# A change to a kernel

A Trainium2 kernel in raw Bass. Each change is traced through the code before it is run; then its result is given, and at the end why.

## The inputs

From the reference program:

~~~python
kernel_name = 'mk_adj_ffn_d1_adj_r2_300630'
_drawn_inputs = setup_inputs
def setup_inputs(seed: int=0):
    np.random.seed(seed)
    _w = jnp.asarray
    def _rec_inputs():
        import jax
        import jax.numpy as jnp
        _gk = jax.random.key(seed)
        x = -0.0002928 + 1 * jax.random.normal(jax.random.fold_in(_gk, 1), (64, 128, 128), jnp.float32)
        _a = jax.random.bernoulli(jax.random.fold_in(_gk, 2), 0.0625, (64, 128, 128))
        adj = _a.astype(jnp.int32)
        return (x, adj)
    x, adj = _rec_inputs()
    def _L0_gnn_setup():
        import jax, jax.numpy as jnp
        import numpy as np
        NEG_INF = -9000000000000000.0
        ALPHA = 0.2
        key = jax.random.key(seed)
        k1, k2, k3, k4 = jax.random.split(key, 4)
        B, N, Fin, Fout = (8, 1024, 128, 128)
        h = jax.random.normal(k1, (B, N, Fin), dtype=jnp.float32)
        adj = jax.random.randint(k2, (B, N, N), 0, 2, dtype=jnp.int32)
        W = jax.random.normal(k3, (Fin, Fout), dtype=jnp.float32) * 0.05
        a = jax.random.normal(k4, (2 * Fout, 1), dtype=jnp.float32) * 0.05
        return {'h': h, 'adj': adj, 'W': W, 'a': a}
    _L0_gnn_all = _L0_gnn_setup()
    _L0_gnn_in = {k: v for k, v in _L0_gnn_all.items() if k in ('W', 'a')}
    del _L0_gnn_all
    def _L0_ffn_setup():
        import jax, jax.numpy as jnp
        import numpy as np
        B, T, D, H, E = (16, 2048, 128, 256, 8)
        key = jax.random.key(seed)
        ks = jax.random.split(key, 5)
        x = jax.random.normal(ks[0], (B, T, D), dtype=jnp.float32)
        gate_w = jax.random.normal(ks[1], (D, E), dtype=jnp.float32) * 0.02
        gate_b = jnp.zeros((E,), dtype=jnp.float32)
        W1 = jax.random.normal(ks[2], (E, D, H), dtype=jnp.float32) * 0.02
        b1 = jnp.zeros((E, H), dtype=jnp.float32)
        W2 = jax.random.normal(ks[3], (E, H, D), dtype=jnp.float32) * 0.02
        b2 = jnp.zeros((E, D), dtype=jnp.float32)
        return {'x': x, 'gate_w': gate_w, 'gate_b': gate_b, 'W1': W1, 'b1': b1, 'W2': W2, 'b2': b2}
    _L0_ffn_all = _L0_ffn_setup()
    _L0_ffn_in = {k: v for k, v in _L0_ffn_all.items() if k in ('gate_w', 'gate_b', 'W1', 'b1', 'W2', 'b2')}
    del _L0_ffn_all
    return {'x': x, 'adj': adj, 'L0_gnn_W': _L0_gnn_in['W'], 'L0_gnn_a': _L0_gnn_in['a'], 'L0_ffn_gate_w': _L0_ffn_in['gate_w'], 'L0_ffn_gate_b': _L0_ffn_in['gate_b'], 'L0_ffn_W1': _L0_ffn_in['W1'], 'L0_ffn_b1': _L0_ffn_in['b1'], 'L0_ffn_W2': _L0_ffn_in['W2'], 'L0_ffn_b2': _L0_ffn_in['b2']}
def setup_inputs(seed=0):
    import zlib
    import numpy as np
    out = dict(_drawn_inputs(seed))
    spreads = {'L0_ffn_gate_b': (0.0, 0.49), 'L0_ffn_b1': (0.0, 0.8), 'L0_ffn_b2': (0.0, 0.365)}
    factors = {'L0_ffn_gate_w': 2.783, 'L0_ffn_W1': 6.515, 'L0_ffn_W2': 5.918}
    for name, (base, spread) in spreads.items():
        noise = np.random.default_rng([zlib.crc32(name.encode()), seed]).standard_normal(out[name].shape)
        drawn = base * np.exp(spread * noise) if base else spread * noise
        out[name] = jnp.asarray(drawn.astype(out[name].dtype))
    for name, factor in factors.items():
        out[name] = (out[name] * factor).astype(out[name].dtype)
    return out
~~~

## The kernel

This version passes the check below. Parts that the changes do not touch are left out, as marked.

~~~python
from contextlib import ExitStack
import concourse.bass as bass
from concourse import mybir
F32 = mybir.dt.float32
F32R = mybir.dt.float32r
BF16 = mybir.dt.bfloat16
I32 = mybir.dt.int32
ALU = mybir.AluOpType
ACT = mybir.ActivationFunctionType
AX_X = mybir.AxisListType.X
P = 128
GB = 8
E = 8
HC = 2
NC = E * (E - 1) // 2
REGION = 64 * P
NT = 64
NU = 2 * NT + NC - 1
LATE = NC
UP = 160
AHEAD = 6
WORDS = UP // 2
WE = P + 8 + 2 + 8
WK = P + 8 + 2
SHIFT, RSTD, CW, TOK = P, P + 1, P + 2, P + 2 + E
ROW = TOK + 1
ROW_STEP = 144
B1 = HC * P
W2C = B1 + HC
B2C = W2C + HC * P
WCOLS = B2C + P
XR = 24
WR = 8
HR = 4
XN = 4
ABSENT = -1000.0
XA = 4
XS = 6
TF = 128
FIELD = TF * E
WORD_MAX = ((E - 1) * TF + NT) * FIELD + NT * E + E - 1
HALF_MASK = -(2.0 ** 52)
SLOPE = 0.2
XB = 5
WB = 3
BOUNDED = "a word of the table holds two tiles (0 to 64) and two experts (0 to 7), a field each"
EPS = 1e-5
def build(nc, x, adj, W, a, gate_w, gate_b, W1, b1, W2, b2, out, sorted_rows):
    NG = x.shape[0] // GB
    N_GRAPHS = x.shape[0]
    x_v = x.rearrange("(i g) n d -> i n g d", g=GB)
    adj_v = adj.rearrange("(i g) n m -> i n g m", g=GB)
    out_v = out.rearrange("g n d -> (g n) d")
    with ExitStack() as ctx:
        def sb(name, shape, dt=F32):
            return ctx.enter_context(nc.sbuf_tensor(name, shape, dt))
        def sem(name):
            return ctx.enter_context(nc.semaphore(name))
        wh_ps = ctx.enter_context(nc.psum_tensor("wh_ps", [P, 3, 512], F32))
        at_ps = ctx.enter_context(nc.psum_tensor("at_ps", [P, 3, 512], F32))
        q_ps = ctx.enter_context(nc.psum_tensor("q_ps", [P, 1024], F32))
        ident = sb("ident", [P, P])
        mask_diag = sb("mask_diag", [P, P], BF16)
        mask_rows = sb("mask_rows", [32, P], BF16)
        ones_bf = sb("ones_bf", [P, 512], BF16)
        earlier = sb("earlier", [P, P], BF16)
        selector_raw = sb("selector_raw", [32, 2 * GB, P])
        selector = sb("selector", [32, 2 * GB, P], F32R)
        place_i = sb("place_i", [P, E], I32)
        place = sb("place", [P, E])
        class_i = sb("class_i", [P, NC], I32)
        class_no = sb("class_no", [P, NC])
        region_i = sb("region_i", [P, NC], I32)
        region = sb("region", [P, NC])
        first_i = sb("first_i", [P, NC], I32)
        pair = sb("pair", [P, 2, NC])
        expert_no = sb("expert_no", [P, E])
        member = sb("member", [P, 2, E, NC])
        lower = sb("lower", [P, E, E])
        slot_i = sb("slot_i", [P, NT], I32)
        slot_no = sb("slot_no", [P, NT])
        unit_i = sb("unit_i", [P, UP], I32)
        unit_no = sb("unit_no", [P, UP])
        value_cols = sb("value_cols", [P, 2, E + 1], BF16)
        part_i = sb("part_i", [P, 1], I32)
        part = sb("part", [P, 1])
        minus_half = sb("minus_half", [P, 2 * GB])
        half_col = sb("half_col", [P, 1])
        centre = sb("centre", [P, P])
        w_raw = sb("w_raw", [P, P])
        wT = sb("wT", [P, P])
        gate_raw = sb("gate_raw", [P, E])
        gate_a = sb("gate_a", [P, E + 2])
        w_ext = sb("w_ext", [P, WE])
        gb_row = sb("gb_row", [P, E])
        b1_rows = sb("b1_rows", [E * HC, P])
        b2_raw = sb("b2_raw", [65, E, P])
        b2_part = sb("b2_part", [65, E, P], BF16)
        b2_rest = sb("b2_rest", [65, E, P])
        experts = sb("experts", [P, E, WCOLS])
        unit_w = sb("unit_w", [P, WR, W2C])
        unit_x = sb("unit_x", [P, XS, P])
        xnT = sb("xnT", [P, NT + 1, P])
        xin = xnT[:, 1:1 + XB * GB, :].rearrange("n (b g) d -> n b g d", g=GB)
        adj_sb = sb("adj_sb", [P, 2, GB * P], I32)
        mask = sb("mask", [P, 2, GB * P], BF16)
        bn = sb("bn", [P, 2 * GB, 6])
        stat = sb("stat", [P, 6, 2 * GB])
        minus_mean = sb("minus_mean", [P, GB, 2])
        rstd = sb("rstd", [P, 2, 2 * GB])
        bn_start = sb("bn_start", [P, 4, GB, 6])
        stat_start = sb("stat_start", [P, 5, GB])
        rstd_start = sb("rstd_start", [P, 4, GB])
        xT = sb("xT", [P, GB, P])
        wh = sb("wh", [P, WB, GB, WK + 1])
        x_gate = sb("x_gate", [P, N_GRAPHS, E])
        s_cols = sb("s_cols", [P, 2, 2, GB], F32R)
        s_rows = sb("s_rows", [32, P], F32R)
        scores = sb("scores", [P, GB * P])
        lrelu = sb("lrelu", [P, GB * P])
        less_max = sb("less_max", [P, GB])
        probs = sb("probs", [P, GB, P])
        probsT = sb("probsT", [P, GB, P])
        rowinv = sb("rowinv", [P, GB])
        rows = sb("rows", [P, N_GRAPHS + 1, ROW_STEP])
        logits = sb("logits", [P, N_GRAPHS, E])
        r_exp = sb("r_exp", [P, GB, E])
        key = sb("key", [P, GB, E])
        top = sb("top", [P, GB, E])
        key2 = sb("key2", [P, GB, E])
        top2 = sb("top2", [P, GB, E])
        weight = sb("weight", [P, GB, E])
        small = sb("small", [P, 16, GB])
        chosen = sb("chosen", [P, GB + 1, NC], BF16)
        rank = sb("rank", [P, 2, GB + 1, NC])
        slot = sb("slot", [P, GB, NC])
        pos_f = sb("pos_f", [P, GB])
        pos = sb("pos", [P, N_GRAPHS], I32)
        count = sb("count", [P, NC])
        cum = sb("cum", [P, 2, NC])
        before = sb("before", [P, NC])
        skip = sb("skip", [P, NC])
        passed = sb("passed", [P, 16, NC])
        row_f = sb("row_f", [P, 16])
        row_of = sb("row_of", [P, NT], I32)
        bounds = sb("bounds", [P, 2])
        until = sb("until", [P, NC])
        here = sb("here", [P, NC])
        here_e = sb("here_e", [P, E, NC])
        used = sb("used", [P, E])
        used_before = sb("used_before", [P, E, E])
        place_in = sb("place_in", [P, E])
        used_total = sb("used_total", [P, 1], BF16)
        unit_at = sb("unit_at", [P, E])
        units = sb("units", [P, E, UP], BF16)
        odd_units = sb("odd_units", [1, WORDS])
        table = sb("table", [1, WORDS], I32)
        xn = sb("xn", [P, XN, P])
        hid = sb("hid", [P, HR, HC, P])
        consts = sem("consts")
        x_loaded = [sem(f"x_loaded{k}") for k in range(XB)]
        adj_loaded = [sem(f"adj_loaded{k}") for k in range(2)]
        gnn_loaded = sem("gnn_loaded")
        gb_loaded = sem("gb_loaded")
        experts_loaded = sem("experts_loaded")
        b2_loaded = sem("b2_loaded")
        centre_ready = sem("centre_ready")
        filled = sem("filled")
        setup_pe = sem("setup_pe")
        setup_act = sem("setup_act")
        b2_step = sem("b2_step")
        start_step = sem("start_step")
        ln_step = sem("ln_step")
        rstd_start_ready = sem("rstd_start_ready")
        rstd_ready = sem("rstd_ready")
        mask_ready = sem("mask_ready")
        xT_done = sem("xT_done")
        xT_ready = sem("xT_ready")
# ... lines 179 to 206 left out
        xn_ready = sem("xn_ready")
        xnT_done = sem("xnT_done")
        xnT_ready = sem("xnT_ready")
        unit_ready = sem("unit_ready")
        up_done = sem("up_done")
        hid_ready = sem("hid_ready")
        down_done = sem("down_done")
        o_added = sem("o_added")
        o_stored = sem("o_stored")
        LS = 4
        LN = 4
        RT = 20
        PL = 3
        def bank(ps, g):
            return ps[:, g // 3, :], g % 3
        def expert_in(word, k):
            return within(word >> 17 if k == 0 else word & (E - 1), E - 1)
        def tile_times(word, k, size):
            if k == 0:
                return within((word & ((TF - 1) * FIELD)) // 64 * (size * 64 // FIELD), NT * size)
            return within((word & ((TF - 1) * E)) * (size // E), NT * size)
        def of_unit(ps, n, width):
            return ps[:, n // 2 % 3, n % 2 * width:(n % 2 + 1) * width]
        def pair_end(n):
            return min(n // 2 * 2 + 2, NU)
        def within(value, most):
            return nc.s_assert_within(value, 0, most, skip_runtime_bounds_check_because=BOUNDED)
        block = ctx.enter_context(nc.Block())
        @block.sync
        def _(sp):
            def load_x(g):
                if g >= XB:
                    sp.wait_ge(x1_ready, g - XB + 1)
                sp.dma_start(xin[:, g % XB, :, :], x_v[g]).then_inc(x_loaded[g % XB], 16)
            def load_adj(g):
                if g >= 2:
                    sp.wait_ge(mask_ready, g - 1)
                sp.dma_start(adj_sb[:, g % 2, :].rearrange("n (g m) -> n g m", g=GB), adj_v[g])\
                    .then_inc(adj_loaded[g % 2], 16)
            load_x(0)
            sp.dma_start(w_raw[:, :], W).then_inc(gnn_loaded, 16)
            sp.dma_start(gate_raw[:, :], gate_w).then_inc(gnn_loaded, 16)
            sp.dma_start(gate_a[:, E:E + 1], a[0:P, :]).then_inc(gnn_loaded, 16)
            sp.dma_start(gate_a[:, E + 1:E + 2], a[P:2 * P, :]).then_inc(gnn_loaded, 16)
            sp.dma_start(b1_rows[:, :], b1.rearrange("e (c p) -> (e c) p", c=HC)).then_inc(gnn_loaded, 16)
            load_adj(0)
            load_x(1)
            load_adj(1)
            load_x(2)
            sp.dma_start(gb_row[:, :], gate_b.rearrange("(o e) -> o e", o=1).broadcast_to([P, E])).then_inc(gb_loaded, 16)
            sp.dma_start(experts[:, :, 0:B1], W1.rearrange("e d h -> d e h")).then_inc(experts_loaded, 16)
            w2_v = W2.rearrange("e (c p) d -> c p e d", c=HC)
            for c in range(HC):
                sp.dma_start(experts[:, :, W2C + c * P:W2C + (c + 1) * P], w2_v[c]).then_inc(experts_loaded, 16)
            b2_v = b2.rearrange("(o e) d -> o e d", o=1)
            sp.wait_ge(filled, 2)
            for k in range(3):
                sp.dma_start(b2_raw[32 * k:32 * k + 1, :, :], b2_v).then_inc(b2_loaded, 16)
            load_x(3)
            load_x(4)
            for g in range(2, NG):
                load_adj(g)
                if g + 3 < NG:
                    load_x(g + 3)
            sp.wait_ge(o_stored, 16 * NT)
        @block.gpsimd
        def _(pool):
            def rstd_of_start(g):
                pool.wait_ge(start_step, LS * g + LS)
                nc.gpsimd.tensor_tensor(rstd_start[:, g, :], stat_start[:, 4, :], minus_half[:, 0:GB], ALU.pow)\
                    .then_inc(rstd_start_ready, 1)
# ... lines 278 to 303 left out
            for hi in range(2, E + 1):
# ... lines 305 to 307 left out
                nc.gpsimd.memset(pair[:, 0, at:at + n], float(E - hi))
                nc.gpsimd.iota(class_i[:, at:at + n], pattern=[[1 if rising else -1, n]],
                               base=at if rising else at + n - 1, channel_multiplier=0)
                nc.gpsimd.iota(first_i[:, at:at + n], pattern=[[-1 if rising else 1, n]],
                               base=E - 1 if rising else E - n, channel_multiplier=0).then_inc(consts, 1)
            pool.wait_ge(consts, 13)
            nc.gpsimd.tensor_copy(place[:, :], place_i[:, :])
# ... lines 315 to 318 left out
            def sort_rows(first, last):
                for t in range(first, last):
                    nc.gpsimd.indirect_dma_start(
                        out=sorted_rows, out_offset=bass.IndirectOffsetOnAxis(ap=pos[:, t:t + 1], axis=0),
                        in_=rows[:, t + 1, 0:ROW], in_offset=None).then_inc(rows_sorted, 16)
            def rstd_of(i):
                w = GB if i + 4 >= NG else 2 * GB
                pool.wait_ge(ln_step, LN * i + LN)
                if i >= 2:
                    pool.wait_ge(wh_ready, min(i + 3, NG))
                nc.gpsimd.tensor_tensor(rstd[:, i % 2, 0:w], stat[:, 5, 0:w], minus_half[:, 0:w], ALU.pow)\
                    .then_inc(rstd_ready, 1)
# ... lines 331 to 350 left out
            def store_tile(q):
                pool.wait_ge(o_added, min(2 * q + LATE + 1, NU))
                nc.gpsimd.indirect_dma_start(
                    out=out_v, out_offset=bass.IndirectOffsetOnAxis(ap=rows[:, q + 1, TOK:TOK + 1].bitcast(I32), axis=0),
                    in_=rows[:, q + 1, 0:P], in_offset=None).then_inc(o_stored, 16)
# ... lines 356 to 358 left out
            for q in range(NT):
                load_tile(q)
                if q >= first_store and (q - first_store) % 2 == 1:
                    store_tile(stored)
                    stored += 1
# ... lines 364 to 366 left out
        def _(act):
            def make_mask(g):
                act.wait_ge(adj_loaded[g % 2], 16 * (g // 2) + 16)
                if g >= 2:
                    act.wait_ge(scores_done, 2 * (g - 1))
                nc.scalar.activation(mask[:, g % 2, :], adj_sb[:, g % 2, :], ACT.Sign, bias=half_col[:, :], scale=-1.0)\
                    .then_inc(mask_ready, 1)
            def copy_xT(g, h):
                act.wait_ge(xT_done, 2 * g + h + 1)
                if g >= 1:
                    act.wait_ge(wh_done, g)
                nc.scalar.activation(xT[:, 4 * h:4 * h + 4, :].rearrange("d g n -> d (g n)"), q_ps[:, h * 512:(h + 1) * 512],
                                     ACT.Copy).then_inc(xT_ready, 1)
            def copy_wh(g):
                act.wait_ge(wh_done, g + 1)
                if g < 4:
                    act.wait_ge(rstd_start_ready, g + 1)
                    by = rstd_start[:, g, :]
                else:
                    act.wait_ge(rstd_ready, g - 3)
                    by = rstd[:, g % 2, GB:2 * GB]
# ... lines 388 to 399 left out
            def copy_s(g):
                act.wait_ge(s_done, g + 1)
                if g >= 1:
                    act.wait_ge(scores_done, 2 * g)
                nc.scalar.activation(s_rows[:, :], q_ps[0:32, 0:P], ACT.Copy).then_inc(s_ready, 1)
            def copy_scores(g, h):
                act.wait_ge(scores_done, 2 * g + h + 1)
                if g >= 1:
                    act.wait_ge(lrelu_ready, 2 * (g - 1) + h + 1)
                nc.scalar.activation(scores[:, h * 512:(h + 1) * 512], q_ps[:, h * 512:(h + 1) * 512], ACT.Copy)\
                    .then_inc(scores_copied, 1)
# ... lines 411 to 420 left out
            def copy_probsT(g, h):
                act.wait_ge(probsT_done, 2 * g + h + 1)
                if g >= 1 and h == 0:
                    act.wait_ge(attn_done, 3 * g)
                nc.scalar.activation(probsT[:, 4 * h:4 * h + 4, :].rearrange("m g n -> m (g n)"),
                                     q_ps[:, h * 512:(h + 1) * 512], ACT.Copy).then_inc(probsT_ready, 1)
            def exp_router(g):
                act.wait_ge(router_step, RT * g + 5)
                nc.scalar.activation(r_exp[:, :, :], logits[:, g * GB:(g + 1) * GB, :], ACT.Exp).then_inc(router_exp, 1)
            def copy_rank(g):
                act.wait_ge(rank_done, g + 1)
                if g >= 2:
                    act.wait_ge(place_step, PL * (g - 1))
                nc.scalar.activation(rank[:, g % 2, :, :].rearrange("n g c -> n (g c)"), q_ps[:, 0:(GB + 1) * NC], ACT.Copy)\
                    .then_inc(rank_ready, 1)
# ... lines 436 to 455 left out
            for i in range(NG):
                if 1 <= i and i + 1 < NG:
                    copy_s(i + 1)
                exp(i)
                if 1 <= i and i + 1 < NG:
                    copy_scores(i + 1, 0)
                    copy_scores(i + 1, 1)
# ... lines 463 to 485 left out
            def gelu(n):
                act.wait_ge(up_done, pair_end(n))
                if n >= HR:
                    act.wait_ge(down_done, n - HR + 1)
                for c in range(HC):
                    last = nc.scalar.activation(hid[:, n % HR, c, :], of_unit(wh_ps, n, HC * P)[:, c * P:(c + 1) * P], ACT.Gelu,
                                                bias=unit_w[:, n % WR, B1 + c:B1 + c + 1])
                last.then_inc(hid_ready, 1)
            def normalise(q):
                act.wait_ge(tile_loaded[q % XR], 16 * (q // XR) + 16)
                if q >= XN:
                    act.wait_ge(xnT_done, q - XN + 1)
                t = rows[:, q + 1, :]
                nc.scalar.activation(xn[:, q % XN, :], t[:, 0:P], ACT.Identity, bias=t[:, SHIFT:SHIFT + 1],
                                     scale=t[:, RSTD:RSTD + 1]).then_inc(xn_ready, 1)
            def copy_xnT(q):
                act.wait_ge(xnT_done, q + 1)
                nc.scalar.activation(xnT[:, q + 1, :], q_ps[:, (q % 2) * 512:(q % 2) * 512 + P], ACT.Copy)\
                    .then_inc(xnT_ready, 1)
            for q in range(5):
                normalise(q)
                if q >= 2:
                    copy_xnT(q - 2)
            for n in range(NU):
                gelu(n)
                if n % 2 == 1:
# ... lines 512 to 516 left out
        def _(dve):
# ... lines 518 to 545 left out
            def leaky(g, h):
                cols = slice(h * 512, (h + 1) * 512)
                dve.wait_ge(scores_copied, 2 * g + h + 1)
                if g >= 1:
                    dve.wait_ge(exp_ready, 2 * (g - 1) + h + 1)
                nc.vector.scalar_tensor_tensor(out=lrelu[:, cols], in0=scores[:, cols], scalar=SLOPE, in1=scores[:, cols],
                                               op0=ALU.mult, op1=ALU.max).then_inc(lrelu_ready, 1)
            def row_max(g, h):
                dve.wait_ge(lrelu_ready, 2 * g + h + 1)
                nc.vector.tensor_reduce(less_max[:, 4 * h:4 * h + 4],
                                        lrelu[:, h * 512:(h + 1) * 512].rearrange("n (g m) -> n g m", g=4), AX_X, ALU.max,
                                        negate=True).then_inc(max_ready, 1)
            def softmax_shift(g):
                leaky(g, 0)
                leaky(g, 1)
                row_max(g, 0)
                row_max(g, 1)
            def row_sums(g, b):
                n = 3 if b < 2 else 2
                dve.wait_ge(attn_done, 3 * g + b + 1)
                nc.vector.reciprocal(rowinv[:, 3 * b:3 * b + n],
                                     at_ps[:, b, 0:n * (WK + 1)].rearrange("n (k c) -> n k c", k=n)[:, :, WK])\
                    .then_inc(rowinv_ready, 1)
# ... lines 569 to 586 left out
            def of_x1(i, k):
                if k == 0:
                    dve.wait_ge(x1_ready, i + 1)
                last = nc.vector.bn_stats(bn[:, k, :], rows[:, 1 + i * GB + k, 0:P])
                if k == GB - 1 and i + 4 >= NG:
                    last.then_inc(ln_step, 1)
            def of_x(i, k):
                g = i + 4
                if k == 0:
                    dve.wait_ge(x_loaded[g % XB], 16 * (g // XB) + 16)
                last = nc.vector.bn_stats(bn[:, GB + k, :], xin[:, g % XB, k, :])
                if k == GB - 1:
                    last.then_inc(ln_step, 1)
            def norms(i):
                w = GB if i + 4 >= NG else 2 * GB
                if i >= 1:
                    dve.wait_ge(rstd_ready, i)
# ... lines 604 to 619 left out
            def over_e(t):
                return t[:, :, None].broadcast_to([P, GB, E])
            def of(t, g):
                return t[:, g * GB:(g + 1) * GB]
            def step(g, n):
                dve.wait_ge(router_step, RT * g + n)
# ... lines 626 to 632 left out
            def gate_scale(g):
                step(g, 1)
                nc.vector.tensor_tensor(of(logits, g), of(logits, g), over_e(rstd[:, g % 2, 0:GB]), ALU.mult)\
                    .then_inc(router_step, 1)
            def gate_bias(g):
                step(g, 2)
                nc.vector.tensor_tensor(of(logits, g), of(logits, g), gb_row[:, None, :].broadcast_to([P, GB, E]), ALU.add)\
                    .then_inc(router_step, 1)
            def gate_max(g):
                step(g, 3)
                nc.vector.tensor_reduce(m1, of(logits, g), AX_X, ALU.max).then_inc(router_step, 1)
            def gate_shift(g):
                step(g, 4)
                nc.vector.tensor_tensor(of(logits, g), of(logits, g), over_e(m1), ALU.subtract).then_inc(router_step, 1)
            def first_keys(g):
                step(g, 5)
                nc.vector.scalar_tensor_tensor(out=kk, in0=of(logits, g), scalar=0.0, in1=places, op0=ALU.is_ge, op1=ALU.mult)\
                    .then_inc(router_step, 1)
            def first_place(g):
                step(g, 6)
                nc.vector.tensor_reduce(k1, kk, AX_X, ALU.max).then_inc(router_step, 1)
            def first_is(g):
                step(g, 7)
                nc.vector.tensor_tensor(tt, places, over_e(k1), ALU.is_equal).then_inc(router_step, 1)
            def exp_total(g):
                dve.wait_ge(router_exp, g + 1)
                nc.vector.tensor_reduce(total, ex, AX_X, ALU.add).then_inc(router_step, 1)
            def others(g):
                step(g, 9)
                nc.vector.scalar_tensor_tensor(out=kk, in0=tt, scalar=-2.0, in1=ex, op0=ALU.mult, op1=ALU.add)
                nc.vector.reciprocal(p1, total).then_inc(router_step, 1)
            def second_max(g):
                step(g, 10)
                nc.vector.tensor_reduce(e2, kk, AX_X, ALU.max).then_inc(router_step, 1)
            def second_is(g):
                step(g, 11)
                nc.vector.tensor_tensor(kk2, kk, over_e(e2), ALU.is_ge).then_inc(router_step, 1)
            def second_keys(g):
                step(g, 12)
                nc.vector.tensor_tensor(kk2, kk2, places, ALU.mult)
                nc.vector.tensor_tensor(ww, ex, over_e(p1), ALU.mult).then_inc(router_step, 1)
            def second_place(g):
                step(g, 13)
                nc.vector.tensor_reduce(k2, kk2, AX_X, ALU.max).then_inc(router_step, 1)
            def pair_order(g):
                step(g, 14)
                nc.vector.tensor_tensor(hi, k1, k2, ALU.max)
                nc.vector.tensor_tensor(lo, k1, k2, ALU.min)
                nc.vector.tensor_tensor(tt2, places, over_e(k2), ALU.is_equal).then_inc(router_step, 1)
            def pair_sides(g):
                step(g, 15)
                nc.vector.scalar_tensor_tensor(out=tri, in0=hi, scalar=-3.0, in1=hi, op0=ALU.add, op1=ALU.mult)
                nc.vector.tensor_tensor(tt2, tt2, tt, ALU.add).then_inc(router_step, 1)
            def pair_class(g):
                step(g, 16)
                nc.vector.scalar_tensor_tensor(out=cls, in0=tri, scalar=0.5, in1=lo, op0=ALU.mult, op1=ALU.add)\
                    .then_inc(router_step, 1)
                nc.vector.tensor_tensor(rows[:, 1 + g * GB:1 + (g + 1) * GB, CW:CW + E], tt2, ww, ALU.mult)\
                    .then_inc(router_step, 1)
            def pair_chosen(g):
                step(g, 18)
                nc.vector.tensor_tensor(chosen[:, 0:GB, :], class_no[:, None, :].broadcast_to([P, GB, NC]),
                                        cls[:, :, None].broadcast_to([P, GB, NC]), ALU.is_equal).then_inc(router_step, 2)
            def slots(g):
                dve.wait_ge(rank_ready, g + 1)
                nc.vector.tensor_tensor(slot[:, :, :], rank[:, g % 2, 0:GB, :], chosen[:, 0:GB, :], ALU.mult)\
                    .then_inc(place_step, 1)
            def sum_slots(g):
                dve.wait_ge(place_step, PL * g + 1)
                nc.vector.tensor_reduce(pos_f[:, :], slot[:, :, :], AX_X, ALU.add).then_inc(place_step, 1)
            def store_slots(g):
                dve.wait_ge(place_step, PL * g + 2)
                nc.vector.tensor_copy(pos[:, g * GB:(g + 1) * GB], pos_f[:, :]).then_inc(place_step, 1)
# ... lines 706 to 779 left out
            for i in range(NG):
                if i == 0:
                    for b in range(3):
                        row_sums(0, b)
                        for k in range(3 * b, min(3 * b + 3, GB)):
                            x1(0, k)
                    gates(0)
# ... lines 787 to 795 left out
                    split_s(2)
                else:
                    rows_and_first(i)
                    if i + 1 < NG:
# ... lines 800 to 810 left out
                    nc.vector.tensor_tensor(b2_rest[:, :, :], b2_raw[:, :, :], b2_part[:, :, :], ALU.subtract)\
                        .then_inc(b2_step, 1)
                    dve.wait_ge(b2_step, 3)
                    nc.vector.tensor_copy(b2_part[:, :, :], b2_rest[:, :, :]).then_inc(b2_step, 1)
                    dve.wait_ge(b2_step, 4)
                    nc.vector.tensor_copy(experts[32:33, :, B2C:WCOLS], b2_part[32:33, :, :])
                    nc.vector.tensor_tensor(b2_raw[:, :, :], b2_rest[:, :, :], b2_part[:, :, :], ALU.subtract)\
                        .then_inc(b2_step, 1)
                    dve.wait_ge(b2_step, 5)
                    nc.vector.tensor_copy(experts[64:65, :, B2C:WCOLS], b2_raw[64:65, :, :]).then_inc(b2_step, 1)
            slots(NG - 2)
            sum_slots(NG - 2)
            store_slots(NG - 2)
            gate_sum(NG - 1)
            gate_scale(NG - 1)
            gate_bias(NG - 1)
            gate_max(NG - 1)
            gate_shift(NG - 1)
            first_keys(NG - 1)
            first_place(NG - 1)
            first_is(NG - 1)
            exp_total(NG - 1)
            others(NG - 1)
            second_max(NG - 1)
            second_is(NG - 1)
            second_keys(NG - 1)
            second_place(NG - 1)
            pair_order(NG - 1)
            pair_sides(NG - 1)
            pair_class(NG - 1)
            pair_chosen(NG - 1)
            slots(NG - 1)
            sum_slots(NG - 1)
            store_slots(NG - 1)
            base = rank[:, (NG - 1) % 2, GB, :]
            def table_wait(n):
                dve.wait_ge(table_step, n)
            nc.vector.tensor_tensor(cum[:, 0, :], base, region[:, :], ALU.subtract)
            nc.vector.tensor_copy(slot_no[:, :], slot_i[:, :])
            nc.vector.tensor_copy(unit_no[:, :], unit_i[:, :])
            nc.vector.tensor_scalar(expert_no[:, :], place[:, :], -1.0, float(E), ALU.mult, ALU.add)
            nc.vector.tensor_scalar(value_cols[:, 0, E:E + 1], part[:, :], 1.0, None, ALU.add)
            nc.vector.tensor_scalar(value_cols[:, 1, E:E + 1], part[:, :], float(E), float(E), ALU.mult, ALU.add)
            nc.vector.tensor_scalar(bounds[:, 0:1], part[:, :], float(P), None, ALU.mult)
            nc.vector.tensor_scalar(bounds[:, 1:2], part[:, :], float(P), float(P), ALU.mult, ALU.add).then_inc(table_step, 1)
            table_wait(1)
            nc.vector.tensor_scalar(value_cols[:, 0, 0:E], expert_no[:, :], float(TF), None, ALU.mult)
            nc.vector.tensor_copy(value_cols[:, 1, 0:E], expert_no[:, :])
            nc.vector.tensor_tensor(lower[:, :, :], expert_no[:, None, :].broadcast_to([P, E, E]),
                                    expert_no[:, :, None].broadcast_to([P, E, E]), ALU.is_lt)
            for k in range(2):
                nc.vector.tensor_tensor(member[:, k, :, :], pair[:, None, k, :].broadcast_to([P, E, NC]),
                                        expert_no[:, :, None].broadcast_to([P, E, NC]), ALU.is_equal)
            nc.vector.tensor_scalar(skip[:, :], cum[:, 0, :], -1.0, float(REGION), ALU.mult, ALU.add).then_inc(table_step, 1)
            k = 0
            for step in (1, 2, 4, 8, 16):
                table_wait(2 + k)
                nc.vector.tensor_copy(cum[:, (k + 1) % 2, 0:step], cum[:, k % 2, 0:step])
                nc.vector.tensor_tensor(cum[:, (k + 1) % 2, step:NC], cum[:, k % 2, step:NC], cum[:, k % 2, 0:NC - step],
                                        ALU.add).then_inc(table_step, 1)
                k += 1
            after = cum[:, k % 2, :]
            table_wait(7)
            def find_rows(c):
                if c >= 1:
                    dve.wait_ge(rows_known, c)
                at = slot_no[:, 16 * c:16 * c + 16]
                nc.vector.tensor_tensor(passed[:, :, :], at[:, :, None].broadcast_to([P, 16, NC]),
                                        after[:, None, :].broadcast_to([P, 16, NC]), ALU.is_ge).then_inc(table_step, 1)
                table_wait(3 * c + 8)
                nc.vector.tensor_tensor(passed[:, :, :], passed[:, :, :], skip[:, None, :].broadcast_to([P, 16, NC]),
                                        ALU.mult).then_inc(table_step, 1)
                table_wait(3 * c + 9)
                nc.vector.tensor_reduce(row_f[:, :], passed[:, :, :], AX_X, ALU.add).then_inc(table_step, 1)
                table_wait(3 * c + 10)
                nc.vector.tensor_tensor(row_of[:, 16 * c:16 * c + 16], at, row_f[:, :], ALU.add).then_inc(rows_known, 1)
            for c in range(4):
                find_rows(c)
            nc.vector.tensor_tensor(before[:, :], after, skip[:, :], ALU.add)
            nc.vector.tensor_scalar(until[:, :], after, bounds[:, 1:2], None, ALU.min)
            nc.vector.tensor_tensor(member[:, 0, :, :], member[:, 0, :, :], member[:, 1, :, :], ALU.add)\
                .then_inc(table_step, 1)
            table_wait(20)
            nc.vector.tensor_scalar(before[:, :], before[:, :], -float(REGION), bounds[:, 0:1], ALU.add, ALU.max)\
                .then_inc(table_step, 1)
            table_wait(21)
            nc.vector.tensor_tensor(here[:, :], before[:, :], until[:, :], ALU.is_lt).then_inc(table_step, 1)
            table_wait(22)
            nc.vector.tensor_tensor(here_e[:, :, :], member[:, 0, :, :], here[:, None, :].broadcast_to([P, E, NC]), ALU.mult)\
                .then_inc(table_step, 1)
            table_wait(23)
            nc.vector.tensor_reduce(used[:, :], here_e[:, :, :], AX_X, ALU.max).then_inc(table_step, 1)
            table_wait(24)
            with nc.allow_low_precision("a count of experts, 8 at most"):
                nc.vector.tensor_reduce(used_total[:, :], used[:, :], AX_X, ALU.add).then_inc(table_step, 1)
            nc.vector.tensor_tensor(used_before[:, :, :], lower[:, :, :], used[:, None, :].broadcast_to([P, E, E]), ALU.mult)\
                .then_inc(table_step, 1)
            table_wait(26)
            nc.vector.tensor_reduce(place_in[:, :], used_before[:, :, :], AX_X, ALU.add).then_inc(table_step, 1)
            table_wait(27)
            nc.vector.scalar_tensor_tensor(out=place_in[:, :], in0=used[:, :], scalar=ABSENT, in1=place_in[:, :],
                                           op0=ALU.mult, op1=ALU.add).then_inc(table_step, 1)
            table_wait(28)
            dve.wait_ge(starts_done, 1)
            nc.vector.tensor_tensor(unit_at[:, :], place_in[:, :], wh_ps[:, 2, 0:1].broadcast_to([P, E]), ALU.add)\
                .then_inc(table_step, 1)
            table_wait(29)
            nc.vector.tensor_tensor(units[:, :, :], unit_no[:, None, :].broadcast_to([P, E, UP]),
                                    unit_at[:, :, None].broadcast_to([P, E, UP]), ALU.is_equal).then_inc(table_step, 1)
            dve.wait_ge(table_done, 1)
            nc.vector.tensor_copy(odd_units[0:1, :], wh_ps[0:1, 1, 0:WORDS]).then_inc(table_step, 1)
            table_wait(31)
            nc.vector.scalar_tensor_tensor(out=table[0:1, :], in0=wh_ps[0:1, 0, 0:WORDS], scalar=float(FIELD),
                                           in1=odd_units[0:1, :], op0=ALU.mult, op1=ALU.add).then_inc(table_ready, 1)
            rows_flat = rows[:, :, :].rearrange("n t w -> n (t w)")
            xnT_flat = xnT[:, :, :].rearrange("n t w -> n (t w)")
            def copy_weights(n, e):
                nc.vector.tensor_copy(unit_w[:, n % WR, :], experts[:, bass.ds(e, 1), 0:W2C]).then_inc(unit_ready, 1)
            def load_word(j):
                return nc.values_load(table[0:1, j:j + 1], engines=[mybir.EngineType.DVE], min_val=0, max_val=WORD_MAX,
                                      skip_runtime_bounds_check_because=BOUNDED)
            def copy_x(n, word):
                at = tile_times(word, n % 2, P)
                dve.wait_ge(xnT_ready, min(n // 2 + 1, NT))
                nc.vector.tensor_copy(unit_x[:, n % XS, :], xnT_flat[:, bass.ds(at, P)]).then_inc(unit_ready, 1)
            def combine(n, word):
                at = tile_times(word, n % 2, ROW_STEP)
                e = expert_in(word, n % 2)
                dve.wait_ge(down_done, pair_end(n))
                if n >= 1:
                    dve.wait_ge(o_added, n)
                o = rows_flat[:, bass.ds(at, P)]
                nc.vector.scalar_tensor_tensor(out=o, in0=of_unit(at_ps, n, P), scalar=rows_flat[:, bass.ds(at + e + CW, 1)],
                                               in1=o, op0=ALU.mult, op1=ALU.add).then_inc(o_added, 1)
            dve.wait_ge(table_ready, 1)
            dve.wait_ge(setup_act, 3)
            dve.wait_ge(experts_loaded, 48)
            words = [load_word(j) for j in range(AHEAD // 2 + 1)]
            for n in range(AHEAD):
                copy_weights(n, expert_in(words[n // 2], n % 2))
            for n in range(XA):
                copy_x(n, words[n // 2])
            for j in range((NU + 1) // 2):
                n = 2 * j
                for k in range(2):
                    if n + k + AHEAD < NU:
                        copy_weights(n + k + AHEAD, expert_in(words[j + AHEAD // 2], k))
                    if n + k + XA < NU:
                        copy_x(n + k + XA, words[j + XA // 2])
                if n + 2 + AHEAD < NU:
                    words.append(load_word(j + 1 + AHEAD // 2))
                for k in range(2):
                    if n + k < NU:
                        combine(n + k, words[j])
        @block.tensor
        def _(pe):
            def keep_busy(count):
                for _ in range(count):
                    nc.tensor.matmul(q_ps[:, 0:512], ones_bf[:, 0:P], ones_bf[:, :], start=True, stop=True)
            pe.wait_ge(filled, 1)
            keep_busy(10)
            pe.wait_ge(centre_ready, 1)
            pe.wait_ge(gnn_loaded, 80)
            nc.tensor.matmul(wh_ps[:, 0, 0:P], centre[:, :], w_raw[:, :], start=True, stop=True)
            nc.tensor.matmul(wh_ps[:, 0, P:2 * P], w_raw[:, :], centre[:, :], start=True, stop=True).then_inc(setup_pe, 1)
            nc.tensor.matmul(wh_ps[:, 0, 2 * P:2 * P + E], centre[:, :], gate_raw[:, :], start=True, stop=True)\
                .then_inc(setup_pe, 1)
            nc.tensor.transpose(wh_ps[:, 1, 16:16 + E * HC], b1_rows[:, :], ident[0:E * HC, 0:E * HC])
            pe.wait_ge(setup_act, 1)
            nc.tensor.matmul(wh_ps[:, 1, 0:E + 2], wT[:, :], gate_a[:, :], start=True, stop=True).then_inc(setup_pe, 1)
            def turn_x(g):
                pe.wait_ge(x_loaded[g % XB], 16 * (g // XB) + 16)
                for h in range(2):
                    if g == 1:
                        pe.wait_ge(scores_copied, 1 + h)
                    elif g == 2:
                        pe.wait_ge(scores_copied, 3 + h)
                    elif g == 3:
                        pe.wait_ge(xT_ready, 5 + h)
                    elif g >= 4:
                        pe.wait_ge(probsT_ready, 2 * (g - 3) + 1 + h)
                        if g >= 5 and h == 0:
                            pe.wait_ge(rank_ready, g - 4)
                    for k in range(4 * h, 4 * h + 4):
                        last = nc.tensor.transpose(q_ps[:, k * P:(k + 1) * P], xin[:, g % XB, k, :], ident[:, :])
                    last.then_inc(xT_done, 1)
            def project(g):
                if g >= 1:
                    pe.wait_ge(wh_ready, g)
                else:
                    pe.wait_ge(setup_act, 3)
                for k in range(GB):
                    if k % 4 == 0:
                        pe.wait_ge(xT_ready, 2 * g + 1 + k // 4)
                    dst, o = bank(wh_ps, k)
                    last = nc.tensor.matmul(dst[:, o * WE:(o + 1) * WE], xT[:, k, :], w_ext[:, :], start=True, stop=True)
                last.then_inc(wh_done, 1)
            def score(g):
                pe.wait_ge(split_step, 2 * g + 2)
                if g == 0:
                    pe.wait_ge(consts, 6)
                if g == 0:
                    pe.wait_ge(xT_ready, 2)
                elif g == 1:
                    pe.wait_ge(probsT_ready, 2)
                elif g + 1 < NG:
                    pe.wait_ge(xT_ready, 2 * (g + 2))
                else:
                    pe.wait_ge(probsT_ready, 2 * (g - 1))
                    pe.wait_ge(rank_ready, g - 3)
                nc.tensor.transpose(q_ps[0:32, 0:P], s_cols[:, :, :, :].bitcast(F32).rearrange("n h w g -> n (h w g)"),
                                    ident[:, :]).then_inc(s_done, 1)
                pe.wait_ge(s_ready, g + 1)
                pe.wait_ge(mask_ready, g + 1)
                for h in range(2):
                    cols = slice(h * 512, (h + 1) * 512)
                    nc.tensor.matmul(q_ps[:, cols], mask_rows[:, :], ones_bf[0:32, :], start=True, stop=False)
                    nc.tensor.matmul(q_ps[:, cols], mask_diag[:, :], mask[:, g % 2, cols], start=False, stop=False)
                    nc.tensor.matmul(q_ps[:, cols], s_rows[:, :],
                                     selector[:, h * 4:(h + 1) * 4, :].rearrange("k g m -> k (g m)"), start=False, stop=False)
                    for k in range(h * 4, (h + 1) * 4):
                        last = nc.tensor.matmul(q_ps[:, k * P:(k + 1) * P], selector[:, GB + k, :], s_rows[:, :],
                                                start=False, stop=(k % 4 == 3))
                    last.then_inc(scores_done, 1)
            def attend(g):
                for h in range(2):
                    pe.wait_ge(exp_ready, 2 * g + 1 + h)
                    if g == 0:
                        pe.wait_ge(xT_ready, 3 + h)
                    else:
                        pe.wait_ge(scores_copied, 2 * min(g + 1, NG - 1) + 1 + h)
                    for k in range(4 * h, 4 * h + 4):
                        last = nc.tensor.transpose(q_ps[:, k * P:(k + 1) * P], probs[:, k, :], ident[:, :])
                    last.then_inc(probsT_done, 1)
                if g >= 1:
                    pe.wait_ge(logits_ready, g)
                for h in range(2):
                    pe.wait_ge(probsT_ready, 2 * g + 1 + h)
                    for k in range(4 * h, 4 * h + 4):
                        dst, o = bank(at_ps, k)
                        last = nc.tensor.matmul(dst[:, o * (WK + 1):(o + 1) * (WK + 1)], probsT[:, k, :], wh[:, g % WB, k, :],
                                                start=True, stop=True)
                        if k in (2, 5, 7):
                            last.then_inc(attn_done, 1)
            def count_ranks(g):
                pe.wait_ge(router_step, RT * (g + 1))
                if g >= 1:
                    pe.wait_ge(rank_ready, g)
                start_at = region if g == 0 else rank[:, (g - 1) % 2, GB, :]
                flat = chosen[:, :, :].rearrange("n g c -> n (g c)")
                nc.tensor.matmul(q_ps[:, 0:(GB + 1) * NC], earlier[:, :], flat[:, :], start=True, stop=False)
                for s in range(1, GB + 1):
                    nc.tensor.matmul(q_ps[:, s * NC:(GB + 1) * NC], ones_bf[:, 0:P], flat[:, 0:(GB + 1 - s) * NC],
                                     start=False, stop=False)
                nc.tensor.matmul(q_ps[:, 0:(GB + 1) * NC].rearrange("n (g c) -> n g c", c=NC), ident[:, :],
                                 start_at[:, None, :].broadcast_to([P, GB + 1, NC]), start=False, stop=True)\
                    .then_inc(rank_done, 1)
            turn_x(0)
            project(0)
            keep_busy(8)
            score(0)
            turn_x(1)
            project(1)
            keep_busy(8)
            for i in range(NG):
                if 1 <= i and i + 1 < NG:
                    score(i + 1)
                attend(i)
                if i == 0:
                    score(1)
                    turn_x(2)
                    project(2)
                if i >= 2:
                    count_ranks(i - 2)
                if i + 3 < NG:
                    turn_x(i + 3)
                    project(i + 3)
            count_ranks(NG - 2)
            count_ranks(NG - 1)
            pe.wait_ge(table_step, 25)
            nc.tensor.matmul(wh_ps[:, 2, 0:1], earlier[:, :], used_total[:, :], start=True, stop=True).then_inc(starts_done, 1)
            pe.wait_ge(table_step, 30)
            for odd in range(2):
                for e in range(E):
                    nc.tensor.matmul(wh_ps[0:1, odd, 0:WORDS], value_cols[:, odd, E:E + 1], units[:, e, odd:UP:2], start=(e == 0),
                                     stop=False)
                for e in range(1, E):
                    last = nc.tensor.matmul(wh_ps[0:1, odd, 0:WORDS], value_cols[:, odd, e:e + 1], units[:, e, odd:UP:2],
                                            start=False, stop=(e == E - 1))
            last.then_inc(table_done, 1)
            experts_bf = experts[:, :, :].bitcast(BF16)
            def turn(q):
                pe.wait_ge(xn_ready, q + 1)
                if q >= 2:
                    pe.wait_ge(xnT_ready, q - 1)
                nc.tensor.transpose(q_ps[:, (q % 2) * 512:(q % 2) * 512 + P], xn[:, q % XN, :], ident[:, :]).then_inc(xnT_done, 1)
            def unit_copies(n):
                if n < XA:
                    return AHEAD + n + 1
                return n + 1 + min(n - XA + 1 + AHEAD, NU)
            def up(n):
                pe.wait_ge(unit_ready, unit_copies(n))
                if n >= 6:
                    pe.wait_ge(hid_ready, pair_end(n - 6))
                for c in range(HC):
                    last = nc.tensor.matmul(of_unit(wh_ps, n, HC * P)[:, c * P:(c + 1) * P], unit_w[:, n % WR, c * P:(c + 1) * P],
                                            unit_x[:, n % XS, :], start=True, stop=True)
                last.then_inc(up_done, 1)
            def load_word(j):
                return nc.values_load(table[0:1, j:j + 1], engines=[mybir.EngineType.PE], min_val=0, max_val=WORD_MAX,
                                      skip_runtime_bounds_check_because=BOUNDED)
            def down(n, word):
                e = expert_in(word, n % 2)
                pe.wait_ge(hid_ready, n + 1)
                if n == 0:
                    pe.wait_ge(b2_step, 6)
                    pe.wait_ge(experts_loaded, 48)
                if n >= 6:
                    pe.wait_ge(o_added, pair_end(n - 6))
                b2_rows = experts_bf[0:65, bass.ds(e, 1), 2 * B2C + 1:2 * WCOLS:2]
                nc.tensor.matmul(of_unit(at_ps, n, P), ones_bf[0:65, 0:P], b2_rows, start=True, stop=False)
                for c in range(HC):
                    last = nc.tensor.matmul(of_unit(at_ps, n, P), hid[:, n % HR, c, :],
                                            experts[:, bass.ds(e, 1), W2C + c * P:W2C + (c + 1) * P],
                                            start=False, stop=(c == HC - 1))
                last.then_inc(down_done, 1)
            for q in range(3):
                turn(q)
            pe.wait_ge(table_ready, 1)
            words = [load_word(j) for j in range(2)]
            up(0)
            up(1)
            for j in range((NU + 1) // 2):
                n = 2 * j
                if j + 3 < NT:
                    turn(j + 3)
                for k in range(2, 4):
                    if n + k < NU:
                        up(n + k)
                if n + 4 < NU:
                    words.append(load_word(j + 2))
                for k in range(2):
                    if n + k < NU:
                        down(n + k, words[j])
_INS = ["x", "adj", "L0_gnn_W", "L0_gnn_a", "L0_ffn_gate_w", "L0_ffn_gate_b", "L0_ffn_W1", "L0_ffn_b1", "L0_ffn_W2",
        "L0_ffn_b2"]
def kernel(**inputs):
    import numpy as np
    import concourse.bacc as bacc
    from concourse.bass_utils import run_bass_kernel_spmd
    nc = bacc.Bacc("TRN2", target_bir_lowering=False, num_devices=1)
    arrays, args = {}, []
    for name in _INS:
        v = np.ascontiguousarray(inputs[name])
        arrays[f"in_{name}"] = v
        args.append(nc.dram_tensor(f"in_{name}", v.shape, mybir.dt.from_np(v.dtype), kind="ExternalInput").ap())
    out = nc.dram_tensor("out_x", inputs["x"].shape, F32, kind="ExternalOutput").ap()
    sorted_rows = nc.dram_tensor("sorted_rows", (NC * REGION, ROW), F32, kind="Internal").ap()
    build(nc, *args, out, sorted_rows)
    r = run_bass_kernel_spmd(nc, [arrays], core_ids=[0])
    return r.results[0]["out_x"]
~~~

## The check

Each version is built for the chip and then run in the instruction-level simulator with its race detector on. The run must end, and the outputs must be finite and agree with the reference within bounds. A version can fail by a data race, a semaphore race, a deadlock, NaN or inf, wrong values, a read of memory that it has not written, or a refusal by the build. The simulator fills memory that was never written with NaN and refuses most reads of bytes that still belong to an earlier tile.

## Change 1, to the kernel above

~~~diff
--- before.py
+++ after.py
@@ -30,12 +30,11 @@
 B2C = W2C + HC * P
 WCOLS = B2C + P
 XR = 24
-WR = 8
+WR = 7
 HR = 4
 XN = 4
 ABSENT = -1000.0
-XA = 4
-XS = 6
+XS = 7
 TF = 128
 FIELD = TF * E
 WORD_MAX = ((E - 1) * TF + NT) * FIELD + NT * E + E - 1
@@ -948,20 +947,15 @@
             words = [load_word(j) for j in range(AHEAD // 2 + 1)]
             for n in range(AHEAD):
                 copy_weights(n, expert_in(words[n // 2], n % 2))
-            for n in range(XA):
+            for n in range(AHEAD):
                 copy_x(n, words[n // 2])
-            for j in range((NU + 1) // 2):
-                n = 2 * j
-                for k in range(2):
-                    if n + k + AHEAD < NU:
-                        copy_weights(n + k + AHEAD, expert_in(words[j + AHEAD // 2], k))
-                    if n + k + XA < NU:
-                        copy_x(n + k + XA, words[j + XA // 2])
-                if n + 2 + AHEAD < NU:
-                    words.append(load_word(j + 1 + AHEAD // 2))
-                for k in range(2):
-                    if n + k < NU:
-                        combine(n + k, words[j])
+            for n in range(NU):
+                if n + AHEAD < NU:
+                    copy_weights(n + AHEAD, expert_in(words[(n + AHEAD) // 2], n % 2))
+                    copy_x(n + AHEAD, words[(n + AHEAD) // 2])
+                if n % 2 == 0 and n + 2 + AHEAD < NU:
+                    words.append(load_word((n + 2 + AHEAD) // 2))
+                combine(n, words[n // 2])
         @block.tensor
         def _(pe):
             def keep_busy(count):
@@ -1101,17 +1095,12 @@
             experts_bf = experts[:, :, :].bitcast(BF16)
             def turn(q):
                 pe.wait_ge(xn_ready, q + 1)
-                if q >= 2:
-                    pe.wait_ge(xnT_ready, q - 1)
                 nc.tensor.transpose(q_ps[:, (q % 2) * 512:(q % 2) * 512 + P], xn[:, q % XN, :], ident[:, :]).then_inc(xnT_done, 1)
             def unit_copies(n):
-                if n < XA:
-                    return AHEAD + n + 1
-                return n + 1 + min(n - XA + 1 + AHEAD, NU)
+                return AHEAD + n + 1 if n < AHEAD else 2 * n + 2
             def up(n):
-                pe.wait_ge(unit_ready, unit_copies(n))
-                if n >= 6:
-                    pe.wait_ge(hid_ready, pair_end(n - 6))
+                if n % 2 == 0:
+                    pe.wait_ge(unit_ready, unit_copies(pair_end(n) - 1))
                 for c in range(HC):
                     last = nc.tensor.matmul(of_unit(wh_ps, n, HC * P)[:, c * P:(c + 1) * P], unit_w[:, n % WR, c * P:(c + 1) * P],
                                             unit_x[:, n % XS, :], start=True, stop=True)
@@ -1121,11 +1110,12 @@
                                       skip_runtime_bounds_check_because=BOUNDED)
             def down(n, word):
                 e = expert_in(word, n % 2)
-                pe.wait_ge(hid_ready, n + 1)
+                if n % 2 == 0:
+                    pe.wait_ge(hid_ready, pair_end(n))
                 if n == 0:
                     pe.wait_ge(b2_step, 6)
                     pe.wait_ge(experts_loaded, 48)
-                if n >= 6:
+                if n >= 6 and n % 2 == 0 and n + 2 >= NU:
                     pe.wait_ge(o_added, pair_end(n - 6))
                 b2_rows = experts_bf[0:65, bass.ds(e, 1), 2 * B2C + 1:2 * WCOLS:2]
                 nc.tensor.matmul(of_unit(at_ps, n, P), ones_bf[0:65, 0:P], b2_rows, start=True, stop=False)
~~~

### Trace

1. The hunks in order.
 - Constants: `WR` 8 to 7, `XS` 6 to 7, and `XA` is removed. This touches the slots of `unit_w` and `unit_x`.
 - DVE loop: `copy_x` now runs `AHEAD` = 6 units ahead, and copies and combines go one unit at a time. It touches `unit_ready`, `words` and `xnT_ready`.
 - `turn`: the wait `xnT_ready, q - 1` is removed. It touches banks 0 and 1 of `q_ps`.
 - `unit_copies`: new counts.
 - `up`: one `unit_ready` wait per pair, and the `hid_ready` wait is removed (`wh_ps`).
 - `down`: one `hid_ready` wait per pair, and the `o_added` wait stays only for the last unit (`at_ps`).

2. Space and names. `unit_w` loses one slot of W2C = 258 words, and `unit_x` gains one of 128 words, so SBUF use falls. `XA` stood in the DVE loop and in `unit_copies`, and both uses are gone from the printed code.

3. Counts of `unit_ready`. The prologue makes 6 weight copies (1 to 6) and 6 x copies (7 to 12). Iteration n then adds weight n+6 and x n+6. Unit 6 gives 13 and 14, and 2*6+2 = 14. Unit 154 gives 310, and 2*154+2 = 310. For m < 6, x of m is increment 7+m, which is `AHEAD + n + 1`. `up(0)` waits for `unit_copies(1)` = 8, `up(2)` for 10, `up(6)` for 16 and `up(154)` for 310. Each covers both units of its pair.

4. Words. Four are loaded first (0 to 3). At n = 0 unit 6 uses `words[3]`, then `load_word(4)` is appended; n = 2 uses `words[4]`. The last append is at n = 146, word 77, and n = 148 uses it for unit 154. The field selector `n % 2` equals (n+6) % 2.

5. Does a seven-slot ring overwrite live data? At iteration n the copies go to slot (n+6) % 7, which is that of unit n-1. `combine(n-1)` came before on this queue, after `dve.wait_ge(down_done, pair_end(n))` for that unit. `down(n-1)` came after `hid_ready`, so `gelu(n-1)` had read its bias and `up(n-1)` had read both operands. Example: n = 1 writes slot 0 after `down_done` 2. At n = 148, unit 154 takes slot 0, last used by unit 147, and `combine(147)` waited for 148. The ring is safe.

6. Can `wh_ps` be rewritten too early? `up(2j+2)` reuses the slots of units 2j-4 and 2j-3. Before it, at `down(2j-2)`, PE waited `hid_ready` for 2j. For up(6), j = 2, PE had waited for 4 against the old need of 2. The old wait was implied.

7. Can `at_ps` be rewritten too early? `down(2j)` needs the combines up to 2j-5. Before it PE waited at `up(2j+2)` for x of unit 2j+3. That copy stands in DVE iteration 2j-3, behind `combine(2j-4)`; VectorE's queue is strict FIFO. For n = 6, unit 9 is copied at iteration 3, after combine(2), and combines 0 and 1 are needed. For n = 152, unit 154 is copied at iteration 148, after combine(147), exactly the last one needed. At n = 154 no later `up` exists, and the condition `n + 2 >= NU` keeps the wait.

8. Could the deeper x prefetch deadlock? At n = 0 `copy_x(6)` needs `xnT_ready` 4, hence `turn(3)` and `copy_xnT(3)`. PE reaches `turn(3)` after up(0) and up(1), which need only 8 of the 12 copies made. ACT's printed prologue performs copies 0 to 2; the later copies stand in left-out lines after `if n % 2 == 1:`. The printed part needs nothing from `combine(0)`. The waits of `gelu` on `down_done` (n-3) are also compatible with a paired `down`: units n and n+1 need at most down n-3. No cycle follows from the printed lines.

9. Now the wait taken from `turn`. Who protects `q_ps`? `turn(q)` writes columns from (q % 2)*512, and `copy_xnT(q-2)` reads the same 128 columns of the same bank. In the steady loop `turn(j+3)` comes after `hid_ready` 2j at `down(2j-2)`. For j = 1, `turn(4)` follows `hid_ready` 2; `gelu(1)` stands behind `copy_xnT(2)` on ACT's strict FIFO, so that trip is closed. Later trips depend on where the unseen lines put the copies.

10. The first trips have no `down` before them. ACT's printed order is normalise(0), normalise(1), normalise(2), copy_xnT(0), normalise(3), copy_xnT(1), normalise(4), copy_xnT(2). PE runs `for q in range(3): turn(q)`. `turn(2)` now waits only for `xn_ready` 3, given by normalise(2), which stands before `copy_xnT(0)`. It then writes `q_ps[:, 0:128]`, which `copy_xnT(0)` reads after `xnT_done` 1.

11. Does another semaphore order that pair? `table_ready` is waited on only after the three turns. `table_step` 30 and earlier waits concern DVE work on the table, and DVE does not wait on `xnT_ready` before `copy_x`. PE's own order puts turn(0) before turn(2), yet says nothing about ACT's read. If PE comes late, turns 0, 1 and 2 issue back to back while ACT starts its copy on `xnT_done` 1. If PE comes early, normalise(2) releases both the copy and turn(2) together. Either way a TensorE write and a ScalarE read meet in bank 0, the situation that the Trainium skill's PSUM page calls a bank collision, which the hardware does not arbitrate.

12. `turn(3)` has the same gap. `xn_ready` 4 comes from normalise(3), before `copy_xnT(1)`. PE's wait of 8 on `unit_ready` at up(0) covers x of unit 1, which needed only `xnT_ready` 1. So nothing proves that copy_xnT(1) has finished with bank 1 either.

13. Weighing. Rings, counts, words, `wh_ps` and `at_ps` all hold. The fault met first is `turn(2)` against `copy_xnT(0)` in bank 0 of `q_ps`, unordered on every schedule and close in time; `turn(3)` against `copy_xnT(1)` follows. Wrong values for tile 0 could result, but the race detector should report the unordered pair first. The forecast is a data race.

Verdict before the run: it fails with a data race (chance of passing: 4 in 100).

### Result

The version failed with a data race.

~~~text
PsumBankConflict: PSUM bank conflict (core 0): Activation READ(q_ps) and the earlier PE WRITE(q_ps) both use PSUM bank 6, partitions 0-31, and nothing orders them: the earlier instruction is PE instruction #521 and engine Activation is only synchronized with PE instructions through #519.
Prior Instruction I-9921 :  PE Matmult wait:S[xn_ready]>=3 out=[dt.float32@q_ps_set:[[1024, 128], [1, 128]]] in=[dt.float32@ident_set:[[128, 128], [1, 128]], dt.float32@xn_set+256:[[512, 128], [1, 128]]] start_tensor_calc=True stop_tensor_calc=True is_transpose=True tile_size=(128, 128) tile_position=(0, 0)  update:S[xnT_done]++1
Current Instruction I-1288 : ACT Activation wait:S[xnT_done]>=1 out=[dt.float32@xnT_set+128:[[8320, 128], [1, 128]]] in=[dt.float32@q_ps_set:[[1024, 128], [1, 128]], 0, 1, 0] func=ActivationFunctionType.Copy  update:S[xnT_ready]++1
~~~

## Trying a fix

Steps 10 and 11 found it. `xn_ready` >= 3, input `xn_set+256` and PE #521 are `turn(2)`; `xnT_done` >= 1 and output `xnT_set+128` are `copy_xnT(0)`, synchronized through PE #519 only. The deleted `xnT_ready` wait must return; it also closes step 12's pair.

~~~diff
--- before.py
+++ after.py
@@ -1096,4 +1096,6 @@
             def turn(q):
                 pe.wait_ge(xn_ready, q + 1)
+                if q >= 2:
+                    pe.wait_ge(xnT_ready, q - 1)
                 nc.tensor.transpose(q_ps[:, (q % 2) * 512:(q % 2) * 512 + P], xn[:, q % XN, :], ident[:, :]).then_inc(xnT_done, 1)
             def unit_copies(n):
~~~

`turn(q)` now follows `copy_xnT(q-2)` for every q from 2, so both banks are free before reuse. The wait adds no increment and no space. `copy_xnT(0)` needs only `turn(0)`, so the prologue cannot lock; the later copies are likely unchanged. The tightest remaining place is n = 152, where the copy for unit 154 follows `combine(147)` only by VectorE's queue order. That order should suffice, so a pass is likely. Chance of passing: 89 in 100.

The patched version passed the check.

The pass confirms that `xnT_ready` orders `turn(2)` and `turn(3)` behind their readers; the patched version was not run on a chip. The patch cures the fault but waits more than needed: step 9 orders `turn(4)`, and later trips are likely ordered too, so it gives up removing those waits. "`copy_xnT(0)` needs only `turn(0)`" holds for its wait alone: on ACT's queue it also stands behind `normalise(2)`, harmlessly. What the forecast says of the later copies rests on left-out lines.

## Why change 1 failed

The deciding rule is that accesses of two engines to one PSUM bank and quadrant need an order between them. It comes from the Trainium skill's PSUM page. Before the change `xnT_ready` 1 gave that order, since `copy_xnT(0)` raises it after its read. A chip could be harmed: colliding reads can return wrong data, and even without a collision tile 2 could replace tile 0 before it is read.

The trace in hindsight. The forecast was right, and steps 10 and 11 decided it. Step 11 overclaims with "Either way a TensorE write and a ScalarE read meet in bank 0": they are unordered, so they may meet, but no printed line makes the overlap certain. The recounts of 8, 14, 16 and 310 in step 3 hold, as do the rings and banks of steps 5 to 7. The pass of the patched version supports those steps and step 8, which rested partly on left-out ACT copies. Step 9 left the later trips to unseen lines, and this pass does not test them, since the patched version waits there as well. The second gap, in step 12, is real in the code, and the patched version closes it with `xnT_ready` 2.

To carry over. When a wait that guards PSUM reuse is removed because a later loop's waits imply it, check the prologue trips that run before that loop, and confirm that the semaphore still waited on is raised after the reader rather than before it on the reader's queue.
